# A two-layer transformer tower with routed and top-two expert feed-forward layers

A Trainium2 kernel in raw Bass, and a series of changes to it. Each change is traced through the code, then its result is given.

The kernel embeds 32 sequences of 512 tokens into `H` with one-hot matmuls, then runs four phases over them: attention `a0`, the routed feed-forward `f0`, attention `a1` and the top-two expert feed-forward `f1`. Each engine has its own instruction stream, built largely by `sweep` or `sweep4`, with most buffers in two slots chosen by `par`. For each normalisation the vector engine puts mean and variance in `MV` and variance plus `EPS` in `VE`; Pool raises that to the power in `half` and writes the normalised rows to `XN` and `XS`, and the tensor engine turns `XS`. Some matmul weights are split into F32R high and low parts, and the tensor engine accumulates in eight PSUM banks that the scalar and vector engines empty. The engines are ordered against each other by counting semaphores such as `consts_set`, `var_ready`, `xc_ready` and `h_done`, most of them waited for at values computed from the sequence index.

## The inputs

The reference program's inputs, by name, type and shape:

~~~text
x: int32 [32, 512]
L0_tok_token_W: float32 [128, 64]
L0_tok_pe: float32 [128, 64]
L0_attn_Wq: float32 [64, 64]
L0_attn_Wk: float32 [64, 64]
L0_ffn_route_id: int32 [64]
L0_ffn_Wi: float32 [128, 64]
L0_ffn_bi: float32 [128]
L0_ffn_Wr: float32 [2, 16, 128, 128]
L0_ffn_br: float32 [2, 16, 128]
L0_ffn_Ws: float32 [2, 1, 128, 128]
L0_ffn_bs: float32 [2, 1, 128]
L0_ffn_Wo: float32 [64, 128]
L0_ffn_bo: float32 [64]
L1_attn_Wq: float32 [64, 64]
L1_attn_bq: float32 [64]
L1_attn_Wk: float32 [64, 64]
L1_attn_bk: float32 [64]
L1_attn_Wv: float32 [64, 64]
L1_attn_bv: float32 [64]
L1_attn_Wo: float32 [64, 64]
L1_attn_bo: float32 [64]
L1_ffn_Wg: float32 [64, 8]
L1_ffn_bg: float32 [8]
L1_ffn_W1: float32 [8, 64, 128]
L1_ffn_b1: float32 [8, 128]
L1_ffn_W2: float32 [8, 128, 64]
L1_ffn_b2: float32 [8, 64]
~~~

## The kernel

This version passes the check below. Parts that the changes do not touch are left out, as marked.

~~~python
from contextlib import ExitStack
import numpy as np
import concourse.bass as bass
from concourse import mybir
F32 = mybir.dt.float32
F32R = mybir.dt.float32r
BF16 = mybir.dt.bfloat16
I32 = mybir.dt.int32
ALU = mybir.AluOpType
ACT = mybir.ActivationFunctionType
AX = mybir.AxisListType.X
P = 128
NSEQ, SEQ, D = 32, 512, 64
NT = SEQ // P
HID = 128
NEXP0, NLAY0 = 16, 2
NEXP1, TOPK = 8, 2
VOCAB = 128
SEP_ID, PAD_ID = 13, 1
EPS = 1e-5
HOTS = 4
PARTS = 3
PIECES = 6
EARLY = 8
CENTRE, LOWER, FUSE, FUSED, NORM = 8, 15, 17, 20, 24
CONSTS = 6
HIGHS, LOWS = 5, 4
FIXED = 5
HALF = SEQ // 2
UP = (2, 3, 4, 7)
BACK = D + 2
WIDE = NEXP1 * HID
SCALE = D ** -0.5
GROUP = SEQ * NSEQ // 64
NG = SEQ // GROUP
WROW = HID + 1
NONE, TAKEN = -3e38, 3e38
OFF = -(2.0 ** 100)
HEAD = [("tok", D), ("pe", HOTS * D), ("iota", 1), ("row", 1), ("ident", P), ("sel", NSEQ), ("mod", NT)]
PLAIN = [("wx", WIDE + HID + NEXP1), ("ct", P),
         ("wq0", P), ("wk0", P), ("wq1", P), ("wk1", P), ("wv", P), ("wo1", D + 1),
         ("cq0", 1), ("ck0", 1), ("cq1", 1), ("ck1", 1), ("cv", 1),
         ("c0", 2 * (D + 1)), ("b2", D), ("w2", NEXP1 * D),
         ("wo0", D), ("bo0", 1), ("ws", NLAY0 * WROW)]
def columns():
    at, n = {}, 0
    for name, width in HEAD + PLAIN:
        at[name] = (n, n + width)
        n += width
    return at, n
class NormSignals:
    def __init__(self, sem, tag):
# ... lines 53 to 89 left out
class MixtureSignals(NormSignals):
    def __init__(self, sem, tag):
# ... lines 92 to 102 left out
        self.back_ps = sem(f"{tag}_back_ps")
def sweep(eng, body, start=0, first=4, last=NSEQ - 6):
    for i in range(start, first):
        body(i, i % 2)
    with eng.Fori(first // 2, last // 2) as pair:
        body(pair * 2, 0)
        body(pair * 2 + 1, 1)
    for i in range(last, NSEQ):
        body(i, i % 2)
def sweep4(eng, body, first=4, last=NSEQ - 8):
    for i in range(first):
        body(i, i % 2, i % 4)
    with eng.Fori(first // 4, last // 4) as four:
        for k in range(4):
            body(four * 4 + k, k % 2, k)
    for i in range(last, NSEQ):
        body(i, i % 2, i % 4)
def known(i):
    return isinstance(i, int)
def has(i):
    return not known(i) or i < NSEQ
def tower_kernel(nc, tokens, route, pack, experts, out):
    at, width = columns()
    n_head = at[HEAD[-1][0]][1]
    with ExitStack() as ctx:
        def sb(name, shape, dt=F32):
            return ctx.enter_context(nc.sbuf_tensor(name, shape, dt))
        def ps(name):
            return ctx.enter_context(nc.psum_tensor(name, [P, 512], F32))
        def sem(name):
            return ctx.enter_context(nc.semaphore(name))
        H = sb("H", [P, NSEQ, NT, D])
        W = sb("W", [P, width])
        WH = sb("WH", [P, WIDE + HID], F32R)
        WL = sb("WL", [P, WIDE + HID], F32R)
        WR = sb("WR", [P, 2, NG, NLAY0 * WROW])
        WS = sb("WS", [P, NLAY0 * WROW])
        WC = sb("WC", [P, 2, NG, NLAY0 * WROW])
        AH = sb("AH", [P, 2, P], F32R)
        AL = sb("AL", [P, 2, P], F32R)
        R1 = sb("R1", [P, 2 * (D + 1)])
        GHL = sb("GHL", [P, 2 * NEXP1], F32R)
        T3 = sb("T3", [P, 1 + HOTS, PARTS, D], BF16)
        rest = sb("rest", [P, 1 + HOTS, D])
        SELB = sb("SELB", [P, NSEQ], BF16)
        SELP = sb("SELP", [P, NSEQ, NSEQ], BF16)
        IDX = sb("IDX", [P, NT, P], BF16)
        PDX = sb("PDX", [P, NT, P], BF16)
        IR = sb("IR", [P, P], F32R)
        IB = sb("IB", [P, P], BF16)
        half = sb("half", [P, NT])
# ... lines 154 to 166 left out
        OH = sb("OH", [P, HOTS, SEQ], BF16)
        OP = sb("OP", [P, 2, SEQ], BF16)
        ST = sb("ST", [P, 2, NT, 6])
        VE = sb("VE", [P, 2, NT])
        MV = sb("MV", [P, 2, NT, 2])
        XC = sb("XC", [P, NT, D])
        XN = sb("XN", [P, 4, NT, D])
        XS = sb("XS", [P, 2, NT, 2 * D], F32R)
        X2 = sb("X2", [P, 2, SEQ], F32R)
        K2 = sb("K2", [P, 2, SEQ], F32R)
        QH = sb("QH", [P, 2, SEQ], F32R)
        Q2 = sb("Q2", [P, 2, SEQ], F32R)
        PT = sb("PT", [P, 2, NT, SEQ])
        nmax = sb("nmax", [P, 2, NT], F32R)
        rec = sb("rec", [P, NT])
        ON = sb("ON", [P, NT, D])
        OT = sb("OT", [P, 2, HALF])
# ... lines 184 to 186 left out
        G = PT[:, :, :, :].rearrange("p a t n -> p (a t) n")
# ... lines 188 to 190 left out
        MK = sb("MK", [P, NT, P], BF16)
        bank = [ps(f"bank{k}") for k in range(8)]
        def w(name, rows=P):
            a, b = at[name]
            return W[0:rows, a:b]
        def f32(ap):
            return ap.bitcast(F32)
        def hb(i):
            return H[:, bass.ds(i, 1), :, :].rearrange("p a t d -> p (a t) d")
        def over(ap, n):
            return ap.unsqueeze(2).to_broadcast([P, NT, n])
# ... lines 202 to 218 left out
        def _(sp):
            sp.dma_start(tk[:, :].rearrange("p (s t) -> p s t", t=NT),
                         tokens.rearrange("s (p t) -> p s t", t=NT)).then_inc(tok_in, 16)
            sp.dma_start(W[:, 0:n_head], pack[:, 0:n_head]).then_inc(head_in, 16)
            step = -(-(width - n_head) // PIECES)
            for a in range(n_head, width, step):
                b = min(a + step, width)
                sp.dma_start(W[:, a:b], pack[:, a:b]).then_inc(pack_in, 16)
            sp.dma_start(route_sb[:, :], route).then_inc(route_in, 16)
            def load_experts(i, par):
                if not known(i) or i >= 2:
                    sp.wait_ge(f0.wc_ready, i - 1)
                for g in range(NG):
                    expert = sp.value_load(route_sb[0:1, bass.ds(i * NG + g, 1)], min_val=0, max_val=NEXP0 - 1)
                    sp.dma_start(WR[:, par, g, :],
                                 experts[bass.ds(expert, 1), :, :].rearrange("a p n -> p (a n)"))\
                        .then_inc(routed_in[par], 16)
            sp.wait_ge(route_in, 16)
            sweep(sp, load_experts)
            out_rows = out.rearrange("b (p t) d -> p b (t d)", t=NT)
            def store(i, par):
                sp.wait_ge(f1.h_done, i + 1)
                sp.dma_start(out_rows[:, bass.ds(i, 1), :],
                             H[:, bass.ds(i, 1), :, :].rearrange("p a t d -> p a (t d)")).then_inc(stored, 16)
            sweep(sp, store)
            sp.wait_ge(stored, 16 * NSEQ)
        @block.gpsimd
        def _(pool):
            pl = nc.gpsimd
            pl.memset(half[:, :], -0.5).then_inc(consts_set, 1)
            pl.memset(MK[:, :, :], 0.0).then_inc(consts_set, 1)
            pl.memset(XN[:, :, :, 0:1], 1.0).then_inc(consts_set, 1)
            pl.memset(f32(XS[:, :, :, 0:1]), 1.0).then_inc(consts_set, 1)
            pl.memset(f32(XS[:, :, :, D:D + 1]), 0.0).then_inc(consts_set, 1)
            pl.memset(R1[:, :], 0.0).then_inc(consts_set, 1)
            pool.wait_ge(consts_set, CONSTS)
            def norm(s, before, phase, i, par, lane):
                pool.wait_ge(s.var_ready, i + 1)
                pl.tensor_tensor(rstd[:, :], VE[:, par, :], half[:, :], ALU.pow).then_inc(sigma_done, 1)
                pl.tensor_tensor(XC[:, :, 1:D], H[:, bass.ds(i, 1), :, 1:D].rearrange("p a t d -> p (a t) d"),
                                 over(MV[:, par, :, 0], D - 1), ALU.subtract).then_inc(s.xc_ready, 1)
                pool.wait_ge(sigma_done, phase * NSEQ + i + 1)
                pool.wait_ge(s.xc_ready, i + 1)
                if (s is a0 or s is a1) and (not known(i) or i >= 4):
                    pool.wait_ge(s.o_ps, i - 3)
                elif (before is a0 or before is a1) and known(i) and i < 4:
                    pool.wait_ge(before.o_ps, NSEQ - 3 + i)
                scale = over(rstd[:, :], D - 1)
                pl.tensor_tensor(XN[:, lane, :, 1:D], XC[:, :, 1:D], scale, ALU.mult).then_inc(xn_done, 1)
                if not known(i) or i >= 2:
                    pool.wait_ge(s.xt_ready, i - 1)
                elif before is not None:
                    pool.wait_ge(before.xt_ready, NSEQ - 1 + i)
                pl.tensor_tensor(XS[:, par, :, 1:D], XC[:, :, 1:D], scale, ALU.mult).then_inc(s.xh_done, 1)
                pool.wait_ge(xn_done, phase * NSEQ + i + 1)
                pool.wait_ge(s.xh_done, i + 1)
                pl.tensor_tensor(XS[:, par, :, D + 1:2 * D], XN[:, lane, :, 1:D], f32(XS[:, par, :, 1:D]),
                                 ALU.subtract).then_inc(s.xs_ready, 1)
            def norm_on(s, before, after, phase, i, par, lane):
                if has(i):
                    norm(s, before, phase, i, par, lane)
                elif after is not None:
                    norm(after, s, phase + 1, i - NSEQ, par, lane)
            def norms(s, before, after, phase):
                def body(i, par, lane):
                    norm_on(s, before, after, phase, i + 3, 1 - par, (lane + 3) % 4)
                sweep4(pool, body)
            for i in range(3):
                norm(a0, None, 0, i, i % 2, i)
            norms(a0, None, f0, 0)
            norms(f0, a0, a1, 1)
            norms(a1, f0, f1, 2)
            norms(f1, a1, None, 3)
        @block.scalar
        def _(act):
            sc_ = nc.scalar
            def embed(i):
                act.wait_ge(emb_ready, i + 1)
                sc_.activation(hb(i), bank[6 + i % 2][:, 0:NT * D].rearrange("p (t d) -> p t d", t=NT),
                               ACT.Copy).then_inc(h0_ready, 1)
            act.wait_ge(head_in, 16)
            sc_.activation(IB[:, :], w("ident"), ACT.Copy).then_inc(early_set, 1)
            sc_.activation(SELB[:, :], w("sel"), ACT.Copy).then_inc(early_set, 1)
            sc_.activation(SELP[:, :, :], w("sel").unsqueeze(2).to_broadcast([P, NSEQ, NSEQ]),
                           ACT.Copy).then_inc(early_set, 1)
# ... lines 304 to 311 left out
            for k, (high, full) in enumerate(highs):
                embed(EARLY + k)
                sc_.activation(high, full, ACT.Copy).then_inc(high_set, 1)
            for i in range(EARLY + HIGHS, EARLY + HIGHS + 2):
                embed(i)
# ... lines 317 to 330 left out
            def evac_x_on(s, after, i, par):
                if has(i):
                    evac_x(s, i, par)
                else:
                    evac_x(after, i - NSEQ, par)
            def evac_o(s, before, src, i, par):
# ... lines 337 to 348 left out
                ins.then_inc(s.ot_ready, 1)
            def attention(s, before, after, layer, meanwhile):
                def evac_q(i, par):
                    act.wait_ge(s.q_ps, i + 1)
                    sc_.activation(QH[:, par, :], bank[1][:, :], ACT.Copy).then_inc(s.qh_ready, 1)
                if before is None:
                    evac_x(s, 0, 0)
# ... lines 356 to 360 left out
                def body(i, par):
# ... lines 362 to 364 left out
                    act.wait_ge(s.ql_ready, i + 1)
                    sc_.activation(Q2[0:1, par, :], bank[7][0:1, :], ACT.Copy).then_inc(s.m_ready, 1)
                    if has(i + 1):
                        evac_q(i + 1, 1 - par)
# ... lines 369 to 378 left out
            def ffn0_in(i, par):
                act.wait_ge(f0.wi_ps, i + 1)
                sc_.activation(F0[:, par, :], bank[1][:, :], ACT.Relu).then_inc(f0.h0_ready, 1)
            attention(a0, None, f0, 0, lambda: ffn0_in(0, 0))
            def ffn0(i, par):
# ... lines 384 to 394 left out
            def group(ap, g):
                return ap.rearrange("k (t g p) -> k g t p", t=NT, g=NG)[:, g, :, :]
            sweep(act, ffn0)
            evac_o(f0, a0, bank[4], NSEQ - 2, 0)
            evac_o(f0, a0, bank[4], NSEQ - 1, 1)
            attention(a1, f0, f1, 1, lambda: None)
            def masks(i, par):
                act.wait_ge(f1.mt_ps, i + 1)
                if not known(i) or i >= 2:
                    act.wait_ge(f1.b2_ps, i - 1)
                sc_.activation(K2[D:D + 2 * NEXP1, par, :], bank[1][D:D + 2 * NEXP1, :],
                               ACT.Copy).then_inc(f1.m2_ready, 1)
            masks(0, 0)
            def gelu(i, e):
                act.wait_ge(f1.u_ps, i * NEXP1 + (e + 1))
                if not known(i) or i >= 1:
                    act.wait_ge(f1.down_ps, i * NEXP1 + (e - 7))
                sc_.activation(G[:, e, :], bank[UP[e % 4]][:, :], ACT.Gelu).then_inc(f1.gelu_ready, 1)
            def ffn1(i, par):
                for e in range(4):
# ... lines 415 to 426 left out
        def _(dve):
            v = nc.vector
            count = [0]
            def link(ins):
                count[0] += 1
                ins.then_inc(dve_chain, 1)
                dve.wait_ge(dve_chain, count[0])
            def blocks(dst, src):
                return v.tensor_tensor(dst[:, :, :], src[:, 0:P].unsqueeze(1).to_broadcast([P, NT, P]),
                                       over(w("mod"), P), ALU.mult)
            def by_step(ap):
                return ap.rearrange("p (t s) -> p s t", t=NT)
# ... lines 439 to 457 left out
            v.tensor_scalar(posn[:, :].rearrange("p (s t) -> p s t", t=NT), by_step(pos[:, :]), -1.0, None,
                            ALU.add).then_inc(pos_ready, 1)
            link(v.memset(w("tok", 1), 0.0))
            a = at["tok"][0]
# ... lines 462 to 466 left out
            def one_hots(i):
                if i % HOTS == 0:
                    q = i // HOTS
                    dve.wait_ge(pos_spread, q + 1)
                    if q >= 2:
                        dve.wait_ge(emb_ready, i - HOTS)
                    v.tensor_scalar(OP[:, q % 2, :], bank[4][:, :], w("row"), None, ALU.is_equal).then_inc(op_ready, 1)
                dve.wait_ge(ids_spread, i + 1)
                if i >= HOTS:
                    dve.wait_ge(emb_ready, i - HOTS + 1)
                v.tensor_scalar(OH[:, i % HOTS, :], bank[2 + i % 2][:, :], w("iota"), None,
                                ALU.is_equal).then_inc(oh_ready, 1)
            dve.wait_ge(pos_turned, 1)
            blocks(PDX, bank[1]).then_inc(pdx_ready, 1)
            def moments(s, i, par):
                for t in range(NT):
                    ins = v.bn_stats(ST[:, par, t, :], H[:, bass.ds(i, 1), t, :].rearrange("p a d -> p (a d)"))
                ins.then_inc(s.stats_ready, 1)
            def moments_end(s, before, i, par):
                dve.wait_ge(s.stats_ready, i + 1)
                if not known(i) or i >= 2:
                    dve.wait_ge(s.xc_ready, i - 1)
                elif before is not None:
                    dve.wait_ge(before.xc_ready, NSEQ - 1 + i)
                v.memset(VE[:, par, :], EPS)
                for t in range(NT):
                    ins = v.bn_aggr(MV[:, par, t, :], ST[:, par, t, :])
                ins.then_inc(s.pair_ready, 1)
                dve.wait_ge(s.pair_ready, i + 1)
                v.tensor_tensor(VE[:, par, :], VE[:, par, :], MV[:, par, :, 1], ALU.add).then_inc(s.var_ready, 1)
            def first_norms(s, i):
                dve.wait_ge(h0_ready, i + 1)
                moments(s, i, i % 2)
                moments_end(s, None, i, i % 2)
            def centre_weights():
                dve.wait_ge(pack_in, 16 * PIECES)
                for name, first, rows in (("wq0", "cq0", D), ("wk0", "ck0", D), ("wq1", "cq1", D),
                                          ("wk1", "ck1", D), ("wv", "cv", D + 1)):
                    kept_ = w(name, rows).rearrange("p (a d) -> p a d", a=2)[:, :, 1:D]
                    v.tensor_scalar(kept_, kept_, w(first, rows), None, ALU.subtract).then_inc(centred, 1)
            def products():
                dve.wait_ge(fused_ready, 1)
                dve.wait_ge(consts_set, CONSTS)
                v.tensor_copy(WS[:, :], w("ws"))
                v.tensor_copy(AH[:, 0, :], bank[0][:, 0:P])
# ... lines 512 to 518 left out
                v.tensor_tensor(AL[:, 1, :], bank[1][:, 0:P], f32(AH[:, 1, :]), ALU.subtract).then_inc(prod_read, 1)
            def low_weights():
                dve.wait_ge(high_set, HIGHS)
                lows = [(WL[0:D, 0:SEQ], bank[0][0:D, :], WH[0:D, 0:SEQ]),
                        (WL[0:D, SEQ:WIDE], bank[1][0:D, :], WH[0:D, SEQ:WIDE]),
                        (WL[:, WIDE:WIDE + HID], bank[5][:, 0:HID], WH[:, WIDE:WIDE + HID]),
                        (GHL[:, NEXP1:2 * NEXP1], bank[5][:, HID:HID + NEXP1], GHL[:, 0:NEXP1])]
                for low, full, high in lows:
                    v.tensor_tensor(low, full, f32(high), ALU.subtract).then_inc(low_set, 1)
            for i in range(NSEQ):
                one_hots(i)
                if i == CENTRE:
                    centre_weights()
                if i == LOWER:
                    low_weights()
                if i == FUSED:
                    products()
                if NORM <= i < NORM + 8 and i % 2 == 0:
                    first_norms(a0, (i - NORM) // 2)
            def moments_on(s, after, i, par):
                if has(i):
                    moments(s, i, par)
                elif after is not None:
                    dve.wait_ge(s.h_done, i - NSEQ + 1)
                    moments(after, i - NSEQ, par)
            def moments_end_on(s, before, after, i, par):
                if has(i):
                    moments_end(s, before, i, par)
                elif after is not None:
                    moments_end(after, s, i - NSEQ, par)
            def attention(s, before, after, base, meanwhile):
                def low_parts(i, par):
                    dve.wait_ge(s.qh_ready, i + 1)
                    v.tensor_tensor(Q2[:, par, :], bank[1][:, :], f32(QH[:, par, :]),
                                    ALU.subtract).then_inc(s.ql_ready, 1)
                def maxima(i, par, tiles):
                    for t in tiles:
                        dve.wait_ge(s.s_ps, i * NT + (t + 1))
                        v.tensor_reduce(nmax[:, par, t:t + 1], bank[2 + t % 2][:, :], axis=AX, op=ALU.max,
                                        negate=True).then_inc(s.max_ready, 1)
                def finish(i, par):
                    o = bank[7][:, 0:NT * BACK].rearrange("p (t d) -> p t d", t=NT)
                    dve.wait_ge(s.back_ps, i + 1)
                    c = base + i * 2
                    v.reciprocal(rec[:, :], o[:, :, D]).then_inc(dve_chain, 1)
                    dve.wait_ge(dve_chain, c + 1)
                    v.tensor_tensor(ON[:, :, :], o[:, :, 0:D], over(rec[:, :], D), ALU.mult).then_inc(dve_chain, 1)
                    dve.wait_ge(dve_chain, c + 2)
                    v.tensor_tensor(hb(i), hb(i), ON[:, :, :], ALU.add).then_inc(s.h_done, 1)
                low_parts(0, 0)
                maxima(0, 0, range(NT))
                def body(i, par):
                    if has(i + 1):
                        low_parts(i + 1, 1 - par)
                        maxima(i + 1, 1 - par, range(2))
                    if not known(i) or i >= 1:
                        finish(i - 1, 1 - par)
                    moments_on(s, after, i + 4, par)
                    if has(i + 1):
                        maxima(i + 1, 1 - par, range(2, NT))
                    moments_end_on(s, before, after, i + 4, par)
                sweep(dve, body)
                meanwhile()
                finish(NSEQ - 1, 1)
            dve.wait_ge(h0_ready, NSEQ)
            def experts_of(i, par):
                if not known(i) or i >= 2:
                    dve.wait_ge(f0.l1_ps, i - 1)
                    dve.wait_ge(f0.h1_ready, i - 1)
                    dve.wait_ge(f0.h2_ready, i - 1)
                dve.wait_ge(routed_in[par], i * (8 * NG) + (16 - 8 * par) * NG)
                for g in range(NG):
                    ins = v.tensor_tensor(WC[:, par, g, :], WR[:, par, g, :], WS[:, :], ALU.add)
                ins.then_inc(f0.wc_ready, 1)
            attention(a0, None, f0, count[0], lambda: experts_of(0, 0))
            base = count[0] + 2 * NSEQ
            def group(ap, g):
                return ap.rearrange("k (t g p) -> k g t p", t=NT, g=NG)[:, g, :, :]
            def layer1(i, par):
                dve.wait_ge(f0.l1_ps, i + 1)
                for g in range(NG):
                    ins = v.tensor_scalar(group(F2[:, par, :], g), group(bank[3][:, :], g),
                                          WC[:, par, g, WROW + HID:WROW + HID + 1], 0.0, ALU.add, ALU.max)
                ins.then_inc(f0.h2_ready, 1)
            def add_back(s, i):
                dve.wait_ge(s.back_ps, i + 1)
                src = bank[0] if s is f1 else bank[7]
                v.tensor_tensor(hb(i), hb(i), src[:, 0:NT * D].rearrange("p (t d) -> p t d", t=NT),
                                ALU.add).then_inc(s.h_done, 1)
            def ffn0(i, par):
                if not known(i) or i >= 3:
                    add_back(f0, i - 3)
                moments_on(f0, a1, i + 4, par)
                if not known(i) or i >= 1:
                    layer1(i - 1, 1 - par)
                moments_end_on(f0, a0, a1, i + 4, par)
                if has(i + 1):
                    experts_of(i + 1, 1 - par)
            sweep(dve, ffn0)
            add_back(f0, NSEQ - 3)
            layer1(NSEQ - 1, 1)
            add_back(f0, NSEQ - 2)
            add_back(f0, NSEQ - 1)
            GATE = 2 * NT + 3
            v.memset(g16[:, :, :], NONE).then_inc(gate_chain, 1)
            dve.wait_ge(gate_chain, 1)
            def gate_sum(i):
                c = 1 + i * GATE
                dve.wait_ge(f1.g_ps, i + 1)
                if not known(i) or i >= 1:
                    dve.wait_ge(gate_chain, c)
                v.tensor_reduce(g16[:, :, 0:NEXP1],
                                bank[1][:, 0:NT * 2 * NEXP1].rearrange("p (t a e) -> p t e a", t=NT, a=2),
                                axis=AX, op=ALU.add).then_inc(gate_chain, 1)
            def gate_sort(i, meanwhile):
                dve.wait_ge(gate_chain, 1 + i * GATE + 1)
                meanwhile()
                for t in range(NT):
                    v.max(top[:, t, :], g16[:, t, 0:NEXP1]).then_inc(gate_chain, 1)
            def gate_choose(i, meanwhile):
                c = 1 + i * GATE
                dve.wait_ge(gate_chain, c + 1 + NT)
                v.memset(top[:, :, TOPK:], NONE).then_inc(gate_chain, 1)
                dve.wait_ge(gate_chain, c + 2 + NT)
                meanwhile()
                for t in range(NT):
                    v.match_replace(took[:, t, :], top[:, t, :], g16[:, t, :], TAKEN).then_inc(gate_chain, 1)
            def gate_masks(i):
                c = 1 + i * GATE
                dve.wait_ge(gate_chain, c + 2 + 2 * NT)
                if not known(i) or i >= 1:
                    dve.wait_ge(f1.mt_ps, i)
                v.tensor_scalar(MK[:, :, D:D + NEXP1], took[:, :, 0:NEXP1], TAKEN / 2, -1.0,
                                ALU.is_lt, ALU.mult).then_inc(gate_chain, 1)
                v.tensor_scalar(MK[:, :, D + NEXP1:D + 2 * NEXP1], took[:, :, 0:NEXP1], TAKEN / 2, None,
                                ALU.is_gt).then_inc(f1.mk_ready, 1)
            def copy_xh(i, par):
                dve.wait_ge(f1.x2_ready, i + 1)
                if not known(i) or i >= 2:
                    dve.wait_ge(f1.b2_ps, i - 1)
                    dve.wait_ge(f1.u_ps, i * NEXP1 - NEXP1)
                v.tensor_copy(K2[0:D, par, :], f32(X2[0:D, par, :])).then_inc(f1.xh_ready, 1)
            def first_gate():
                copy_xh(0, 0)
                gate_sum(0)
                gate_sort(0, lambda: None)
                gate_choose(0, lambda: None)
                gate_masks(0)
# ... lines 667 to 679 left out
        def _(pe):
            mm = nc.tensor.matmul
            pe.wait_ge(consts_set, CONSTS)
            pe.wait_ge(early_set, 2)
            pe.wait_ge(ids_ready, 1)
            mm(bank[0][:, 0:P], idn[:, :], IB[:, :], start=True, stop=True).then_inc(ids_turned, 1)
            def spread_ids(i):
                if i >= 2:
                    pe.wait_ge(oh_ready, i - 1)
                mm(bank[2 + i % 2][:, :], SELB[:, i:i + 1].to_broadcast([P, P]),
                   IDX[:, :, :].rearrange("k t p -> k (t p)"), start=True, stop=True).then_inc(ids_spread, 1)
            def spread_pos(q):
                if q >= 1:
                    pe.wait_ge(op_ready, q)
                else:
                    pe.wait_ge(early_set, 3)
                mm(bank[4][:, :], SELP[:, q * HOTS:(q + 1) * HOTS, :].rearrange("k s j -> k (s j)"),
                   PDX[:, :, :].rearrange("k t p -> k (t p)"), start=True, stop=True).then_inc(pos_spread, 1)
            pe.wait_ge(idx_ready, 1)
            spread_ids(0)
            spread_ids(1)
            pe.wait_ge(pos_ready, 1)
            mm(bank[1][:, 0:P], posn[:, :], IB[:, :], start=True, stop=True).then_inc(pos_turned, 1)
            pe.wait_ge(pdx_ready, 1)
            spread_pos(0)
            pe.wait_ge(parts_ready, 1)
            def embed(i):
# ... lines 707 to 711 left out
                for t in range(NT):
# ... lines 713 to 716 left out
                    for k in range(PARTS):
                        last = mm(o, OP[:, q % 2, cols], T3[:, 1 + member, k, :], start=False, stop=(k == PARTS - 1))
                last.then_inc(emb_ready, 1)
                if i + 2 < NSEQ:
                    spread_ids(i + 2)
                if member == 0 and i + HOTS < NSEQ:
                    spread_pos(q + 1)
            def plain_products():
# ... lines 725 to 730 left out
                mm(bank[5][:, 0:HID + NEXP1], w("ct", D + 1), W[0:D + 1, a + WIDE:a + WIDE + HID + NEXP1],
                   start=True, stop=True).then_inc(prod_ready, 1)
            def fused_products():
                pe.wait_ge(centred, FIXED)
                pe.wait_ge(high_set, HIGHS)
                pe.wait_ge(low_set, LOWS)
                mm(bank[0][:, 0:P], w("wq0", D), w("wk0", D), start=True, stop=True)
                mm(bank[1][:, 0:P], w("wq1", D), w("wk1", D), start=True, stop=True)
                mm(bank[5][:, 0:D + 1], w("wv", D + 1), w("wo1", D + 1), start=True, stop=True)\
                    .then_inc(fused_ready, 1)
            def turn(s, i, par):
                pe.wait_ge(s.xs_ready, i + 1)
                for t in range(NT):
                    last = nc.tensor.transpose(bank[0][:, t * P:(t + 1) * P], f32(XS[:, par, t, :]), w("ident"))
                last.then_inc(s.xt_ready, 1)
            def turn_on(s, after, i, par):
                if has(i):
                    turn(s, i, par)
                    return
                if i > NSEQ:
                    pe.wait_ge(after.x2_ready, i - NSEQ)
                else:
                    pe.wait_ge(s.x2_ready, NSEQ)
                turn(after, i - NSEQ, par)
            def turn_back(s, before, i, par):
                pe.wait_ge(s.ot_ready, i + 1)
                if not known(i) or i >= 1:
                    pe.wait_ge(s.h_done, i)
                elif before is not None:
                    pe.wait_ge(before.h_done, NSEQ)
                if s is a0 or s is a1:
                    back = w("c0") if s is a0 else R1[:, :]
                    o = bank[7][:, 0:NT * BACK].rearrange("p (h j c) -> p j h c", h=2, c=BACK)
                    for j in range(2):
                        last = mm(o[:, j, :, 0:D + 1], OT[:, par, j * P:(j + 1) * P],
                                  back.rearrange("p (h c) -> p h c", h=2), start=True, stop=True)
                else:
                    if s is f1:
                        pe.wait_ge(f1.x2_ready, i + 3 if has(i + 2) else NSEQ)
                    o = bank[0 if s is f1 else 7][:, 0:NT * D].rearrange("p (h j d) -> p j h d", h=2, d=D)
                    for j in range(2):
                        last = nc.tensor.transpose(o[:, j, :, :], OT[:, par, j * P:(j + 1) * P], w("ident"))
                last.then_inc(s.back_ps, 1)
            def attention(s, before, after, layer, meanwhile, rest_before=None):
                def project(i, par):
                    pe.wait_ge(s.x2_ready, i + 1)
                    if not known(i) or i >= 1:
                        pe.wait_ge(s.ql_ready, i)
                    mm(bank[1][:, :], AH[:, layer, :], X2[:, par, :], start=True, stop=False)
                    mm(bank[1][:, :], AL[:, layer, :], X2[:, par, :], start=False, stop=True).then_inc(s.q_ps, 1)
                def scores_for_max(i, par, t):
                    if t == 0:
# ... lines 783 to 787 left out
                    mm(bank[2 + t % 2][:, :], QH[:, par, t * P:(t + 1) * P], X2[:, par, :],
                       start=True, stop=True).then_inc(s.s_ps, 1)
                def spread_max(i, par):
                    pe.wait_ge(s.max_ready, i * NT + NT)
                    if known(i) and i == 0:
                        pe.wait_ge(h0_ready if before is None else before.h_done, NSEQ)
                    if not known(i) or i >= 1:
                        pe.wait_ge(s.m_ready, i)
                    if not known(i) or i >= 2:
                        pe.wait_ge(s.h_done, i - 1)
                    for t in range(NT):
                        last = mm(bank[7][:, t * P:(t + 1) * P], nmax[:, par, t:t + 1].to_broadcast([P, P]),
                                  IR[:, :], start=True, stop=True)
                    last.then_inc(s.m_ps, 1)
                def scores(i, par, kt):
                    if kt == 0:
                        pe.wait_ge(s.m_ready, i + 1)
                    if kt >= 2 or not known(i) or i >= 1:
                        pe.wait_ge(s.e_ready, i * NT + (kt - 1))
                    cols = slice(kt * P, (kt + 1) * P)
                    o = bank[4 + kt % 2][:, :]
                    mm(o, X2[:, par, cols], QH[:, par, :], start=True, stop=False)
                    mm(o, X2[:, par, cols], Q2[:, par, :], start=False, stop=True).then_inc(s.st_ps, 1)
                def values(i, par, lane, kt):
                    pe.wait_ge(s.e_ready, i * NT + (kt + 1))
# ... lines 813 to 817 left out
                    if kt == NT - 1:
                        last.then_inc(s.o_ps, 1)
                if before is not None:
                    pe.wait_ge(before.h0_ready, NSEQ)
# ... lines 822 to 855 left out
            for i in range(NSEQ):
# ... lines 857 to 861 left out
                if i == NSEQ - 4:
                    pe.wait_ge(prod_read, 1)
                    turn(a0, 0, 0)
            pe.wait_ge(high_set, HIGHS + 1)
            def group(ap, g):
                return ap.rearrange("k (t g p) -> k g t p", t=NT, g=NG)[:, g, :, :]
            def enter0(i, par):
                pe.wait_ge(f0.x2_ready, i + 1)
                if not known(i) or i >= 1:
                    pe.wait_ge(f0.h0_ready, i)
                mm(bank[1][:, :], WH[:, WIDE:WIDE + HID], X2[:, par, :], start=True, stop=False)
                mm(bank[1][:, :], WL[:, WIDE:WIDE + HID], X2[:, par, :], start=False, stop=True).then_inc(f0.wi_ps, 1)
            def routed(i, par, l):
# ... lines 875 to 884 left out
                for g in range(NG):
                    last = mm(group(dst[:, :], g), WC[:, par, g, l * WROW:l * WROW + HID],
                              group(src[:, par, :], g), start=True, stop=True)
                last.then_inc(done, 1)
            def leave0(i, par):
                pe.wait_ge(f0.h2_ready, i + 1)
                if not known(i) or i >= 1:
                    pe.wait_ge(f0.ot_ready, i)
                for h in range(2):
                    last = mm(bank[4][h * D:(h + 1) * D, 0:HALF], w("wo0"), F2[:, par, h * HALF:(h + 1) * HALF],
                              start=True, stop=True)
                last.then_inc(f0.o_ps, 1)
            attention(a0, None, f0, 0, lambda: enter0(0, 0))
            pe.wait_ge(a0.max_ready, NSEQ * NT)
            pe.wait_ge(a0.e_ready, NSEQ * NT)
            def ffn0(i, par):
                if has(i + 2):
# ... lines 902 to 917 left out
            def last_turns():
                leave0(NSEQ - 1, 1)
                turn_back(f0, a0, NSEQ - 1, 1)
                pe.wait_ge(f0.ot_ready, NSEQ)
            def gate_scores(i, par):
                pe.wait_ge(f1.x2_ready, i + 1)
                if not known(i) or i >= 1:
                    pe.wait_ge(f1.m2_ready, i)
                for t in range(NT):
                    last = mm(bank[1][:, t * 2 * NEXP1:(t + 1) * 2 * NEXP1], X2[:, par, t * P:(t + 1) * P],
                              GHL[:, :], start=True, stop=True)
                last.then_inc(f1.g_ps, 1)
            def turn_masks(i, par):
                pe.wait_ge(f1.mk_ready, i + 1)
                for t in range(NT):
                    last = mm(bank[1][:, t * P:(t + 1) * P], MK[:, t, :], IB[:, :], start=True, stop=True)
                last.then_inc(f1.mt_ps, 1)
            def up(i, par, e):
                if e == 0:
                    pe.wait_ge(f1.xh_ready, i + 1)
                    pe.wait_ge(f1.m2_ready, i + 1)
                if e >= 4:
                    pe.wait_ge(f1.gelu_ready, i * NEXP1 + (e - 3))
                elif not known(i) or i >= 1:
                    pe.wait_ge(f1.gelu_ready, i * NEXP1 + (e - 3))
                elif e == 3:
                    pe.wait_ge(a1.h_done, NSEQ)
                a = e * HID
                o = bank[UP[e % 4]][:, :]
                mm(o, WH[:, a:a + HID], X2[:, par, :], start=True, stop=False)
                mm(o, WL[0:D + 2 * NEXP1, a:a + HID], K2[0:D + 2 * NEXP1, par, :], start=False, stop=True)\
                    .then_inc(f1.u_ps, 1)
            def down_bias(i, par):
                if not known(i) or i >= 2:
                    pe.wait_ge(f1.ot_ready, i - 1)
                rows = D + 2 * NEXP1
                for h in range(2):
                    last = mm(bank[5 + par][h * D:(h + 1) * D, 0:HALF], w("b2", rows),
                              f32(K2[0:rows, par, h * HALF:(h + 1) * HALF]), start=True, stop=False)
                last.then_inc(f1.b2_ps, 1)
            w2 = w("w2").rearrange("p (e d) -> p e d", e=NEXP1)
            def down(i, par, e):
                pe.wait_ge(f1.gelu_ready, i * NEXP1 + (e + 1))
                for h in range(2):
                    last = mm(bank[5 + par][h * D:(h + 1) * D, 0:HALF], w2[:, e, :],
                              G[:, e, h * HALF:(h + 1) * HALF], start=False, stop=(e == NEXP1 - 1))
                last.then_inc(f1.down_ps, 1)
            attention(a1, f0, f1, 1, lambda: gate_scores(0, 0), last_turns)
            pe.wait_ge(a1.max_ready, NSEQ * NT)
            pe.wait_ge(a1.e_ready, NSEQ * NT)
            turn_masks(0, 0)
            pe.wait_ge(a1.ot_ready, NSEQ)
            def ffn1(i, par):
                for e in range(4):
                    up(i, par, e)
                if has(i + 1):
                    gate_scores(i + 1, 1 - par)
                if not known(i) or i >= 1:
                    for e in range(4, NEXP1):
                        down(i - 1, 1 - par, e)
                for e in range(4, NEXP1):
                    up(i, par, e)
                if has(i + 1):
                    turn_masks(i + 1, 1 - par)
                if not known(i) or i >= 1:
                    turn_back(f1, a1, i - 1, 1 - par)
                down_bias(i, par)
                for e in range(4):
                    down(i, par, e)
                if has(i + 2):
                    pe.wait_ge(f1.x2_ready, i + 2)
                    if not known(i) or i >= 1:
                        pe.wait_ge(f1.h_done, i)
                    turn(f1, i + 2, par)
            sweep(pe, ffn1)
            for e in range(4, NEXP1):
                down(NSEQ - 1, 1, e)
            turn_back(f1, a1, NSEQ - 1, 1)
def kernel(**inputs):
# ... lines 997 to 1000 left out
    pack = np.zeros((P, width), np.float32)
    def put(name, value, row=0):
        value = np.asarray(value)
        if value.ndim == 1:
            value = value[:, None]
        a = at[name][0]
        pack[row:row + value.shape[0], a:a + value.shape[1]] = value
    def twice(m):
        return np.concatenate([m, m], 0)
    def wide(m):
        return np.concatenate([m, m], 1)
    def led(first, m):
        return np.concatenate([first[:, None], m[:, 1:]], 1)
# ... lines 1014 to 1038 left out
        c0[h * D:(h + 1) * D, h, 0:D] = rest
        c0[h * D, h, D] = 1.0
    put("c0", c0.reshape(P, 2 * (D + 1)))
    put("wx", np.concatenate([x["L1_ffn_W1"].transpose(1, 0, 2).reshape(D, WIDE), x["L0_ffn_Wi"].T,
                              x["L1_ffn_Wg"]], 1))
    put("wx", np.concatenate([x["L1_ffn_b1"].reshape(-1), x["L0_ffn_bi"], x["L1_ffn_bg"]])[None, :], D)
    put("wo0", x["L0_ffn_Wo"].T)
    put("bo0", twice(x["L0_ffn_bo"]))
    put("w2", x["L1_ffn_W2"].transpose(1, 0, 2).reshape(HID, NEXP1 * D))
    put("b2", x["L1_ffn_b2"], D + NEXP1)
    put("tok", x["L0_tok_token_W"])
    a = at["pe"][0]
    for h in range(HOTS):
        pack[h * NSEQ:(h + 1) * NSEQ, a + h * D:a + (h + 1) * D] = x["L0_tok_pe"][:NSEQ]
    put("sel", np.repeat(np.eye(NSEQ, dtype=np.float32), NT, 0))
    put("mod", np.tile(np.eye(NT, dtype=np.float32), (NSEQ, 1)))
    ws = np.zeros((P, NLAY0, WROW), np.float32)
    ws[:, :, :HID] = x["L0_ffn_Ws"][:, 0].transpose(2, 0, 1)
    ws[:, :, HID] = x["L0_ffn_bs"][:, 0].T
# ... lines 1058 to 1063 left out
    put("row", np.tile(np.arange(NSEQ, dtype=np.float32), HOTS))
# ... lines 1065 to 1071 left out
    args = [nc.dram_tensor(n, a.shape, mybir.dt.from_np(a.dtype), kind="ExternalInput").ap()
            for n, a in arrays.items()]
    out = nc.dram_tensor("out", (NSEQ, SEQ, D), F32, kind="ExternalOutput").ap()
# ... lines 1075 to 1078 left out
~~~

## The check

Each version is built for the chip and then run in the instruction-level simulator with its race detector on. The run must end, and the outputs must be finite and agree with the reference within bounds. A version can fail by a data race (a PSUM bank conflict among them), a semaphore race, a deadlock, NaN or inf, wrong values, a read of memory that it has not written, or a refusal by the build. The simulator fills memory that was never written with NaN and refuses most reads of bytes that still belong to an earlier tile.

## Change 1, to the kernel above

~~~diff
--- before.py
+++ after.py
@@ -493,7 +493,7 @@
                     ins = v.bn_aggr(MV[:, par, t, :], ST[:, par, t, :])
                 ins.then_inc(s.pair_ready, 1)
                 dve.wait_ge(s.pair_ready, i + 1)
-                v.tensor_tensor(VE[:, par, :], VE[:, par, :], MV[:, par, :, 1], ALU.add).then_inc(s.var_ready, 1)
+                v.tensor_scalar(VE[:, par, :], MV[:, par, :, 1], EPS, None, ALU.add).then_inc(s.var_ready, 1)
             def first_norms(s, i):
                 dve.wait_ge(h0_ready, i + 1)
                 moments(s, i, i % 2)
~~~

The last instruction of `moments_end` becomes a `tensor_scalar` that writes `MV[:, par, :, 1]` plus `EPS` into `VE[:, par, :]`, and the earlier memset of `VE` stays. Two things are to be checked: whether the variances in `MV` are complete when the `tensor_scalar` reads them, and whether its write to `VE` falls after the memset and after Pool's last read of that slot.

Four `bn_aggr` instructions write `MV[:, par, t, :]` for t from 0 to 3, and the fourth carries `then_inc(s.pair_ready, 1)`. The Trainium skill's PSUM page states that VectorE's queue is strict FIFO, so the fourth's completion covers the other three. `dve.wait_ge(s.pair_ready, i + 1)` stands before the `tensor_scalar`, which thus reads four finished variances and adds `EPS` as an immediate.

The memset of `VE[:, par, :]` is ahead of those four on the same queue, so the same wait covers it, and the later write replaces all four columns. Pool reads the slot in its `ALU.pow` line and then issues the subtraction that raises `xc_ready`; each Pool core takes its instructions in order.

Before the memset, `xc_ready` must be at least `i - 1`, which covers sequence `i - 2`, the slot's last user. At a phase start `before.xc_ready` must be at least 31 or 32, covering sequences 30 and 31, slots 0 and 1. Pool reads the slot again only after `var_ready`, which the `tensor_scalar` itself raises, so it sees variance plus `EPS`.

Verdict: it passes the check.

Result: the version passed the check.

## Change 2, to the kernel above

This one passes the check and is taken as given; a later change starts from it.

~~~diff
--- before.py
+++ after.py
@@ -23,8 +23,8 @@
 PIECES = 6
 EARLY = 8
 CENTRE, LOWER, FUSE, FUSED, NORM = 8, 15, 17, 20, 24
-CONSTS = 6
-HIGHS, LOWS = 5, 4
+CONSTS = 7
+HIGHS, LOWS = 5, 6
 FIXED = 5
 HALF = SEQ // 2
 UP = (2, 3, 4, 7)
@@ -40,7 +40,7 @@
 PLAIN = [("wx", WIDE + HID + NEXP1), ("ct", P),
          ("wq0", P), ("wk0", P), ("wq1", P), ("wk1", P), ("wv", P), ("wo1", D + 1),
          ("cq0", 1), ("ck0", 1), ("cq1", 1), ("ck1", 1), ("cv", 1),
-         ("c0", 2 * (D + 1)), ("b2", D), ("w2", NEXP1 * D),
+         ("c0", 2 * (D + 1)), ("b2", D), ("b2low", 1), ("w2", NEXP1 * D),
          ("wo0", D), ("bo0", 1), ("ws", NLAY0 * WROW)]
 def columns():
     at, n = {}, 0
@@ -141,6 +141,8 @@
         AH = sb("AH", [P, 2, P], F32R)
         AL = sb("AL", [P, 2, P], F32R)
         R1 = sb("R1", [P, 2 * (D + 1)])
+        BH = sb("BH", [P, 2, P], F32R)
+        b2h = sb("b2h", [P, D], F32R)
         GHL = sb("GHL", [P, 2 * NEXP1], F32R)
         T3 = sb("T3", [P, 1 + HOTS, PARTS, D], BF16)
         rest = sb("rest", [P, 1 + HOTS, D])
@@ -247,6 +249,7 @@
             pl = nc.gpsimd
             pl.memset(half[:, :], -0.5).then_inc(consts_set, 1)
             pl.memset(MK[:, :, :], 0.0).then_inc(consts_set, 1)
+            pl.memset(f32(BH[:, :, :]), 0.0).then_inc(consts_set, 1)
             pl.memset(XN[:, :, :, 0:1], 1.0).then_inc(consts_set, 1)
             pl.memset(f32(XS[:, :, :, 0:1]), 1.0).then_inc(consts_set, 1)
             pl.memset(f32(XS[:, :, :, D:D + 1]), 0.0).then_inc(consts_set, 1)
@@ -402,7 +405,7 @@
                 act.wait_ge(f1.mt_ps, i + 1)
                 if not known(i) or i >= 2:
                     act.wait_ge(f1.b2_ps, i - 1)
-                sc_.activation(K2[D:D + 2 * NEXP1, par, :], bank[1][D:D + 2 * NEXP1, :],
+                sc_.activation(K2[D:D + 3 * NEXP1, par, :], bank[1][D:D + 3 * NEXP1, :],
                                ACT.Copy).then_inc(f1.m2_ready, 1)
             masks(0, 0)
             def gelu(i, e):
@@ -525,6 +528,12 @@
                         (GHL[:, NEXP1:2 * NEXP1], bank[5][:, HID:HID + NEXP1], GHL[:, 0:NEXP1])]
                 for low, full, high in lows:
                     v.tensor_tensor(low, full, f32(high), ALU.subtract).then_inc(low_set, 1)
+                rows = slice(D, D + 3 * NEXP1)
+                dve.wait_ge(consts_set, CONSTS)
+                link(v.tensor_copy(b2h[rows, :], w("b2")[rows, :]))
+                for h in range(2):
+                    v.scalar_tensor_tensor(BH[rows, h, h * D:(h + 1) * D], f32(b2h[rows, :]), w("b2low")[rows, :],
+                                           w("b2")[rows, :], ALU.mult, ALU.add).then_inc(low_set, 1)
             for i in range(NSEQ):
                 one_hots(i)
                 if i == CENTRE:
@@ -573,9 +582,9 @@
                         maxima(i + 1, 1 - par, range(2))
                     if not known(i) or i >= 1:
                         finish(i - 1, 1 - par)
-                    moments_on(s, after, i + 4, par)
                     if has(i + 1):
                         maxima(i + 1, 1 - par, range(2, NT))
+                    moments_on(s, after, i + 4, par)
                     moments_end_on(s, before, after, i + 4, par)
                 sweep(dve, body)
                 meanwhile()
@@ -609,9 +618,9 @@
                 if not known(i) or i >= 3:
                     add_back(f0, i - 3)
                 moments_on(f0, a1, i + 4, par)
+                moments_end_on(f0, a0, a1, i + 4, par)
                 if not known(i) or i >= 1:
                     layer1(i - 1, 1 - par)
-                moments_end_on(f0, a0, a1, i + 4, par)
                 if has(i + 1):
                     experts_of(i + 1, 1 - par)
             sweep(dve, ffn0)
@@ -650,7 +659,8 @@
                     dve.wait_ge(f1.mt_ps, i)
                 v.tensor_scalar(MK[:, :, D:D + NEXP1], took[:, :, 0:NEXP1], TAKEN / 2, -1.0,
                                 ALU.is_lt, ALU.mult).then_inc(gate_chain, 1)
-                v.tensor_scalar(MK[:, :, D + NEXP1:D + 2 * NEXP1], took[:, :, 0:NEXP1], TAKEN / 2, None,
+                v.tensor_scalar(MK[:, :, D + NEXP1:D + 3 * NEXP1].rearrange("p t (a e) -> p t a e", a=2),
+                                took[:, :, 0:NEXP1].unsqueeze(2).to_broadcast([P, NT, 2, NEXP1]), TAKEN / 2, None,
                                 ALU.is_gt).then_inc(f1.mk_ready, 1)
             def copy_xh(i, par):
                 dve.wait_ge(f1.x2_ready, i + 1)
@@ -796,7 +806,7 @@
                     if not known(i) or i >= 2:
                         pe.wait_ge(s.h_done, i - 1)
                     for t in range(NT):
-                        last = mm(bank[7][:, t * P:(t + 1) * P], nmax[:, par, t:t + 1].to_broadcast([P, P]),
+                        last = mm(bank[7][0:1, t * P:(t + 1) * P], nmax[:, par, t:t + 1],
                                   IR[:, :], start=True, stop=True)
                     last.then_inc(s.m_ps, 1)
                 def scores(i, par, kt):
@@ -950,10 +960,10 @@
             def down_bias(i, par):
                 if not known(i) or i >= 2:
                     pe.wait_ge(f1.ot_ready, i - 1)
-                rows = D + 2 * NEXP1
+                rows = D + 3 * NEXP1
                 for h in range(2):
-                    last = mm(bank[5 + par][h * D:(h + 1) * D, 0:HALF], w("b2", rows),
-                              f32(K2[0:rows, par, h * HALF:(h + 1) * HALF]), start=True, stop=False)
+                    last = mm(bank[5 + par][:, 0:HALF], BH[0:rows, h, :], K2[0:rows, par, h * HALF:(h + 1) * HALF],
+                              start=(h == 0), stop=False)
                 last.then_inc(f1.b2_ps, 1)
             w2 = w("w2").rearrange("p (e d) -> p e d", e=NEXP1)
             def down(i, par, e):
@@ -977,11 +987,11 @@
                         down(i - 1, 1 - par, e)
                 for e in range(4, NEXP1):
                     up(i, par, e)
+                down_bias(i, par)
                 if has(i + 1):
                     turn_masks(i + 1, 1 - par)
                 if not known(i) or i >= 1:
                     turn_back(f1, a1, i - 1, 1 - par)
-                down_bias(i, par)
                 for e in range(4):
                     down(i, par, e)
                 if has(i + 2):
@@ -1045,7 +1055,8 @@
     put("wo0", x["L0_ffn_Wo"].T)
     put("bo0", twice(x["L0_ffn_bo"]))
     put("w2", x["L1_ffn_W2"].transpose(1, 0, 2).reshape(HID, NEXP1 * D))
-    put("b2", x["L1_ffn_b2"], D + NEXP1)
+    put("b2", np.concatenate([x["L1_ffn_b2"]] * 2, 0), D + NEXP1)
+    put("b2low", -np.ones(NEXP1, np.float32), D + 2 * NEXP1)
     put("tok", x["L0_tok_token_W"])
     a = at["pe"][0]
     for h in range(HOTS):
~~~

## Change 3, to the kernel above

~~~diff
--- before.py
+++ after.py
@@ -23,7 +23,7 @@
 PIECES = 6
 EARLY = 8
 CENTRE, LOWER, FUSE, FUSED, NORM = 8, 15, 17, 20, 24
-CONSTS = 6
+CONSTS = 5
 HIGHS, LOWS = 5, 4
 FIXED = 5
 HALF = SEQ // 2
~~~

The change lowers `CONSTS` from 6 to 5 and leaves the six Pool memsets that increment `consts_set` as they are. Two things are to be checked: whether the memset of `R1` is ordered before every other access to `R1`, and whether Pool's own uses of `half`, `XN` and `XS` follow their memsets under the lower count.

Pool issues its memsets in the order `half`, `MK`, `XN`, `XS`, `XS`, `R1`, each adding 1 to `consts_set`. A count of 5 says that the first five are complete and says nothing of `pl.memset(R1[:, :], 0.0)`. `R1` cannot stay zero, since `turn_back` multiplies the output of `a1` by it. It has to receive the product that `fused_products` leaves in `bank[5][:, 0:D + 1]`, whose 65 columns are half of `R1`'s 130.

`products` takes that result on the vector engine. It waits for `fused_ready`, raised by a tensor engine whose own wait on `consts_set` is also 5, and then for `consts_set` at 5. It runs at `i == FUSED`, 20, while Pool's `norm` needs `var_ready`, first raised from `i == NORM`, 24, so no later Pool signal helps. The zero fill and the write of the product into `R1` have no order, and zeros can land on the weights.

`half`, `XN` and `XS` are memsets 1, 3, 4 and 5, so Pool's wait for 5 still covers them. The break is at `R1`.

Verdict: it fails with a data race.

Result: the version failed with a data race.

~~~text
RaceCondition: Single-core race (core 0)
WRITE(R1) without proper synchronization with prior op WRITE(R1) which is Pool instruction #10, but this WRITE is only synchronized with Pool instructions through #9.
Prior Instruction I-510 :  PL Memset out=[dt.float32@R1_set:[[130, 128], [1, 130]]] mode=Const constant=0  update:S[consts_set]++1
Current Instruction I-2881 : DVE TensorCopy out=[dt.float32@R1_set:[[130, 64], [1, 65]]] in=[dt.float32@bank5_set:[[512, 64], [1, 65]]] 
~~~

## Change 4, on top of change 2

~~~diff
--- before.py
+++ after.py
@@ -23,8 +23,8 @@
 PIECES = 6
 EARLY = 8
 CENTRE, LOWER, FUSE, FUSED, NORM = 8, 15, 17, 20, 24
-CONSTS = 7
-HIGHS, LOWS = 5, 6
+CONSTS = 6
+HIGHS, LOWS = 5, 4
 FIXED = 5
 HALF = SEQ // 2
 UP = (2, 3, 4, 7)
~~~

The change sets `CONSTS` to 6 and `LOWS` to 4, while seven memsets still increment `consts_set` and six vector instructions still increment `low_set`. Two things are to be checked: whether the writes of `BH` are ordered before `down_bias` reads it, and whether the memset of `R1` is ordered before `products` and every later access to `R1`.

`BH` is zeroed by the third of seven memsets, so the wait for 6 in `low_weights` covers it before the two `scalar_tensor_tensor` writes. Those raise `low_set` from 4 to 6, and `fused_products` now passes at 4. The tensor engine later executes `pe.wait_ge(prod_read, 1)`; `prod_read` is raised at the end of `products`, at `i == FUSED`, 20, behind the `BH` writes of `i == LOWER`, 15, on the in-order vector queue. `down_bias` comes after that wait, so `BH` is ordered.

Pool's order is `half`, `MK`, `BH`, `XN`, `XS`, `XS`, `R1`, so a count of 6 leaves out exactly `R1`. `turn_back` uses `R1` as the weights of `a1`, which have to come from the 65 columns that `fused_products` leaves in `bank[5][:, 0:D + 1]`. `products` waits for `fused_ready` and for `consts_set` at 6, and the tensor engine also waited only for 6.

Pool's `norm` first signals after `var_ready`, raised from `i == NORM`, 24. At 20, the write of the product into `R1` is therefore unordered against the seventh memset, which can wipe it.

Verdict: it fails with a data race.

Result: the version failed with a data race.

~~~text
RaceCondition: Single-core race (core 0)
WRITE(R1) without proper synchronization with prior op WRITE(R1) which is Pool instruction #11, but this WRITE is only synchronized with Pool instructions through #10.
Prior Instruction I-511 :  PL Memset out=[dt.float32@R1_set:[[130, 128], [1, 130]]] mode=Const constant=0  update:S[consts_set]++1
Current Instruction I-2887 : DVE TensorCopy out=[dt.float32@R1_set:[[130, 64], [1, 65]]] in=[dt.float32@bank5_set:[[512, 64], [1, 65]]] 
~~~

## Change 5, on top of change 1

~~~diff
--- before.py
+++ after.py
@@ -23,7 +23,7 @@
 PIECES = 6
 EARLY = 8
 CENTRE, LOWER, FUSE, FUSED, NORM = 8, 15, 17, 20, 24
-CONSTS = 6
+CONSTS = 5
 HIGHS, LOWS = 5, 4
 FIXED = 5
 HALF = SEQ // 2
@@ -245,7 +245,6 @@
         @block.gpsimd
         def _(pool):
             pl = nc.gpsimd
-            pl.memset(half[:, :], -0.5).then_inc(consts_set, 1)
             pl.memset(MK[:, :, :], 0.0).then_inc(consts_set, 1)
             pl.memset(XN[:, :, :, 0:1], 1.0).then_inc(consts_set, 1)
             pl.memset(f32(XS[:, :, :, 0:1]), 1.0).then_inc(consts_set, 1)
@@ -488,7 +487,7 @@
                     dve.wait_ge(s.xc_ready, i - 1)
                 elif before is not None:
                     dve.wait_ge(before.xc_ready, NSEQ - 1 + i)
-                v.memset(VE[:, par, :], EPS)
+                dve.wait_ge(consts_set, CONSTS)
                 for t in range(NT):
                     ins = v.bn_aggr(MV[:, par, t, :], ST[:, par, t, :])
                 ins.then_inc(s.pair_ready, 1)
~~~

The change removes the Pool memset of `half`, lowers `CONSTS` to 5, and replaces the memset of `VE` in `moments_end` with a wait on `consts_set`. Two things are to be checked: whether `VE[:, par, :]` holds the variance plus `EPS` at every increment of `var_ready`, and whether `half` holds -0.5 whenever `norm` reads it as the exponent of `ALU.pow`.

In the version it starts from, the last line of `moments_end` is a `tensor_scalar` that takes `MV[:, par, :, 1]` plus `EPS` and writes all of `VE[:, par, :]`, raising `var_ready` itself. `VE` is an output only, so it needs no earlier fill. Five memsets remain on Pool, `MK`, `XN`, `XS`, `XS` and `R1`, and they bring `consts_set` to 5, the new `CONSTS`. They stand ahead of Pool's first `var_ready` wait, so the vector engine's new wait is met and `VE` is right.

`half` is declared by `half = sb("half", [P, NT])`, and the deleted `pl.memset(half[:, :], -0.5)` was the line that gave it its value. `norm` still reads it in `pl.tensor_tensor(rstd[:, :], VE[:, par, :], half[:, :], ALU.pow)`.

The first call is `norm(a0, None, 0, i, i % 2, i)` with `i` at 0. Pool passes its wait for 5, waits for `var_ready` to reach 1, and issues the power with `VE[:, 0, :]` filled and the four columns of `half` never stored. That first power already takes its exponent from unwritten memory.

Verdict: it reads memory that it has not written, or goes out of bounds.

Result: the version read memory that it had not written, or went out of bounds.

~~~text
RuntimeError: Attempt to read data for sbuf tensor half (id: 25) accessed memory that's uninitialized
~~~
